# A change to a kernel

A Trainium2 kernel in raw Bass. Each change is traced through the code before it is run; then its result is given, and at the end why.

## The inputs

From the reference program:

~~~python
kernel_name = 'mk_seq_postln_d1_jaxref_r8_8416f4'
_drawn_inputs = setup_inputs
def setup_inputs(seed: int=0):
    np.random.seed(seed)
    _w = jnp.asarray
    def _L0_attn_setup():
        import jax, jax.numpy as jnp
        import numpy as np
        INFTY_APPROX = 1e+30
        ROTARY_BASE = 10000.0
        D_HEAD = 128
        def rope(x, base=ROTARY_BASE):
            *_, length, width = x.shape
            half = width // 2
            positions = jnp.arange(length)[:, None].astype(jnp.float32)
            ang_freqs = jnp.power(base, -jnp.arange(half) / half)[None, :]
            radians = positions * ang_freqs
            cos = jnp.cos(radians).astype(x.dtype)[None, None]
            sin = jnp.sin(radians).astype(x.dtype)[None, None]
            even, odd = jnp.split(x, 2, axis=-1)
            return jnp.concatenate([even * cos - odd * sin, even * sin + odd * cos], axis=-1)
        key = jax.random.key(seed)
        ks = jax.random.split(key, 5)
        B, T, M, H, D = (2, 256, 128, 8, D_HEAD)
        x = jax.random.normal(ks[0], (B, T, M), dtype=jnp.float32)
        scale = M ** (-0.5)
        wq = jax.random.normal(ks[1], (M, H, D), dtype=jnp.float32) * scale
        wk = jax.random.normal(ks[2], (M, H, D), dtype=jnp.float32) * scale
        wv = jax.random.normal(ks[3], (M, H, D), dtype=jnp.float32) * scale
        wo = jax.random.normal(ks[4], (H, D, M), dtype=jnp.float32) * scale
        return {'x': x, 'wq': wq, 'wk': wk, 'wv': wv, 'wo': wo}
    _L0_attn_in = _L0_attn_setup()
    def _L0_ffn_setup():
        import jax, jax.numpy as jnp
        import numpy as np
        EPS = 1e-12
        def rms_norm(t, gamma):
            n = jnp.maximum(jnp.linalg.norm(t, axis=-1, keepdims=True), EPS)
            scale = jnp.sqrt(jnp.asarray(t.shape[-1], t.dtype))
            return t / n * scale * gamma
        key = jax.random.key(seed)
        ks = jax.random.split(key, 4)
        b, s, d = (4, 512, 128)
        e, t = (8, 64)
        hidden = 4 * d
        return {'x': jax.random.normal(ks[0], (b, s, d), dtype=jnp.float32), 'gamma_x': jnp.ones((d,), dtype=jnp.float32), 'gamma_slot': jnp.ones((d,), dtype=jnp.float32), 'slot_embeds': jax.random.normal(ks[1], (e, t, d), dtype=jnp.float32), 'w1': jax.random.normal(ks[2], (d, hidden), dtype=jnp.float32) * (1.0 / np.sqrt(d)), 'w2': jax.random.normal(ks[3], (hidden, d), dtype=jnp.float32) * (1.0 / np.sqrt(hidden))}
    _L0_ffn_in = _L0_ffn_setup()
    _d = {'L0_attn_x': _L0_attn_in['x'], 'L0_attn_wq': _L0_attn_in['wq'], 'L0_attn_wk': _L0_attn_in['wk'], 'L0_attn_wv': _L0_attn_in['wv'], 'L0_attn_wo': _L0_attn_in['wo'], 'L0_ffn_gamma_x': _L0_ffn_in['gamma_x'], 'L0_ffn_gamma_slot': _L0_ffn_in['gamma_slot'], 'L0_ffn_slot_embeds': _L0_ffn_in['slot_embeds'], 'L0_ffn_w1': _L0_ffn_in['w1'], 'L0_ffn_w2': _L0_ffn_in['w2']}
    _x0 = _d['L0_attn_x']
    _d['L0_attn_x'] = jax.random.normal(jax.random.fold_in(jax.random.key(seed), 1), (8, 1024, 128), dtype=_x0.dtype)
    del _x0
    return _d
def setup_inputs(seed=0):
    import zlib
    import numpy as np
    out = dict(_drawn_inputs(seed))
    spreads = {'L0_ffn_gamma_x': (1.0, 0.2), 'L0_ffn_gamma_slot': (1.0, 0.2)}
    factors = {}
    for name, (base, spread) in spreads.items():
        noise = np.random.default_rng([zlib.crc32(name.encode()), seed]).standard_normal(out[name].shape)
        drawn = base * np.exp(spread * noise) if base else spread * noise
        out[name] = jnp.asarray(drawn.astype(out[name].dtype))
    for name, factor in factors.items():
        out[name] = (out[name] * factor).astype(out[name].dtype)
    return out
~~~

## The kernel

This version passes the check below. Parts that the changes do not touch are left out, as marked.

~~~python
from contextlib import ExitStack
import numpy as np
import concourse.bass as bass
from concourse import mybir
P = 128
BANK = 512
ALU = mybir.AluOpType
ACT = mybir.ActivationFunctionType
AX = mybir.AxisListType
F32 = mybir.dt.float32
F32R = mybir.dt.float32r
BF16 = mybir.dt.bfloat16
# ... lines 13 to 19 left out
    def sb(self, name, shape, dt):
        return self.ctx.enter_context(self.nc.sbuf_tensor(name, shape, dt))
    def ps(self, name, shape):
        return self.ctx.enter_context(self.nc.psum_tensor(name, shape, F32))
    def sem(self, name):
        return self.ctx.enter_context(self.nc.semaphore(name))
def matmul_split(pe, out, stat_hi, stat_lo, mov_hi, mov_lo, start, stop):
    pe.matmul(out, stat_hi, mov_hi, start=start, stop=False, skip_group_check=True)
    pe.matmul(out, stat_hi, mov_lo, start=False, stop=False, skip_group_check=True)
    return pe.matmul(out, stat_lo, mov_hi, start=False, stop=stop, skip_group_check=True)
def wait_apart(eng, sem, value, ticks):
    eng.wait_ge(sem, value)
    eng.sem_inc(ticks, 1)
def f32(ap):
    return ap.bitcast(F32)
# ... lines 35 to 42 left out
def prepare_block(nc, x, wq, wk, wv, wo, rope_c, rope_s, kept):
    B, T, M = x.shape
    H = wq.shape[1]
    NT = T // P
    with ExitStack() as ctx:
# ... lines 48 to 75 left out
        def _(act):
# ... lines 77 to 80 left out
            act.activation(kept.x_whole[:, :], ps_x[:, :], ACT.Copy).then_inc(x_copied, 1)
            act.wait_ge(x_copied, 1)
            act.activation(kept.x_t[:, 0, :], kept.x_whole[:, :], ACT.Copy).then_inc(x_hi, 1)
            act.wait_ge(wv_turned, 1)
            act.activation(wv_t[:, :, :], ps_w[:, 0, :].rearrange("p (h m) -> p h m", h=H),
                           ACT.Copy).then_inc(wv_copied, 1)
            act.wait_ge(wvo_made, 1)
            act.activation(kept.wvo[:, :, :], ps_w[:, 1, :].rearrange("p (h m) -> p h m", h=H),
                           ACT.Copy).then_inc(wvo_copied, 1)
        @block.vector
        def _(dve):
            for i, (hi, lo, scale) in enumerate(((WQ_HI, WQ_LO, 1.0 / P), (WK_HI, WK_LO, 1.0))):
                dve.wait_ge(w_landed[i], 16)
                raw = w_raw[:, i, :].rearrange("p (h d) -> p h d", h=H)
                dve.tensor_scalar(kept.w[:, :, hi, :], raw, scale, None, ALU.mult).then_inc(qk_split, 1)
                dve.wait_ge(qk_split, 2 * i + 1)
                dve.scalar_tensor_tensor(kept.w[:, :, lo, :], raw, scale, f32(kept.w[:, :, hi, :]),
                                         ALU.mult, ALU.subtract).then_inc(qk_split, 1)
                if i == 0:
                    dve.wait_ge(x_hi, 1)
                    dve.tensor_tensor(kept.x_t[:, 1, :], kept.x_whole[:, :], f32(kept.x_t[:, 0, :]),
                                      ALU.subtract).then_inc(x_lo, 1)
# ... lines 103 to 119 left out
def rope_tables(T, D):
    half = D // 2
# ... lines 122 to 139 left out
def attention_block(nc, x, kept, y_t, B, H, T):
    NT = T // P
    D = P
# ... lines 143 to 150 left out
    PARTS = ((1, slice(0, T)), (0, slice(6 * P, T)), (0, slice(0, 6 * P)))
    with ExitStack() as ctx:
# ... lines 153 to 168 left out
        neg_max = s.sb("neg_max", [P, 2, NT], F32)
# ... lines 170 to 175 left out
        ps_slot = s.ps("ps_slot", [P, 2, T])
        ps_turn = s.ps("ps_turn", [P, 2, BANK])
        ps_y = s.ps("ps_y", [P, 2, BANK])
# ... lines 179 to 184 left out
        turned = s.sem("turned")
        v_half = s.sem("v_half")
        pv_done = s.sem("pv_done")
        maxed = s.sem("maxed")
# ... lines 189 to 192 left out
        turn_lo = s.sem("turn_lo")
# ... lines 194 to 196 left out
        exped = s.sem("exped")
# ... lines 198 to 203 left out
        def turn_views(bank_no, par, part=0):
            at = 0
            bank = (bank_no + par * NB_TURN) % 2
            for t, j0, j1 in TURN_BANKS[bank_no][1]:
                c = (t % 4) * P
                src = ps_turn[:, bank, at:at + (j1 - j0) * P].rearrange("p (j c) -> p j c", c=P)
                if t < 4:
                    yield pt_low[:, part, j0:j1, c:c + P], src
                elif j0 == 0:
                    yield pt_split[:, part, :, c:c + P], src
# ... lines 214 to 218 left out
        def _(sp):
# ... lines 220 to 228 left out
            def swap(which, raw_count):
                sp.wait_ge(qk_raw, raw_count)
                for half in range(2):
                    sp.dma_start(swapped[which][64 * half:64 * half + 64, :],
                                 unrot[which][64 - 64 * half:128 - 64 * half, :]).then_inc(swap_landed[which], 16)
            sp.sem_inc(w_landed[0], 32)
# ... lines 235 to 240 left out
            def head(b, head_no, par, next_w, new_x):
# ... lines 242 to 246 left out
                else:
                    sp.sem_inc(x_landed[par], 32)
                swap(0, head_no * 2 + 3)
                swap(1, head_no * 2 + 4)
            def batch(b, more):
# ... lines 252 to 259 left out
                else:
                    sp.sem_inc(x_rows_landed, 16)
                sp.wait_ge(y_copied, b + 2)
                sp.dma_start(y_t[b, :, :], y_out[:, :]).then_inc(y_free, 16)
            with sp.Fori(0, B - 2) as b:
                batch(b, True)
            for b in range(B - 2, B):
                batch(b, False)
            sp.wait_ge(y_free, 16 * B + 1)
            for par in range(2):
                sp.wait_ge(w_landed[par], 32 * (B * H // 2 + 1))
                sp.wait_ge(x_landed[par], 32 * (B * H // 2 + 1))
        @block.gpsimd
        def _(pool):
# ... lines 274 to 284 left out
            def mul_cos_k(count):
                wait_apart(pool, qk_raw, count * 2, ticks)
                pool.tensor_tensor(rot[1][:, :], unrot[1][:, :], kept.rope[:, 0, :], ALU.mult).then_inc(cos_made[1], 1)
            def mul_sin(which, count):
                wait_apart(pool, swap_landed[which], count * 32, ticks)
                pool.tensor_tensor(swapped[which][:, :], swapped[which][:, :], kept.rope[:, 1, :],
                                   ALU.mult).then_inc(sin_made[which], 1)
            def norm(head_no, par, slot_no):
                wait_apart(pool, inverted, head_no * 6 + slot_no + 1, ticks)
                for t in SLOT_TILES[slot_no]:
                    tile = probs[:, p_at[t]:p_at[t] + width[t]]
                    pool.tensor_scalar(tile, tile, inv[:, par, stat_col[t]:stat_col[t] + 1], 1.0,
                                       ALU.mult, ALU.mult).then_inc(normed, 1)
# ... lines 298 to 312 left out
            with pool.Fori(0, B) as b:
                wait_apart(pool, x_hi, b + 1, ticks)
                pool.tensor_tensor(kept.x_t[:, 1, :], kept.x_whole[:, :], f32(kept.x_t[:, 0, :]),
                                   ALU.subtract).then_inc(x_lo, 1)
# ... lines 317 to 320 left out
        def _(act):
            def exp(head_no, par, slot_no):
                for i, t in enumerate(SLOT_TILES[slot_no]):
                    c = stat_col[t]
                    act.wait_ge(maxed, head_no * NT + c + 1)
                    src = slot(SCORE_FILLS[slot_no], par)[:, i * BANK:i * BANK + width[t]]
                    last = act.activation(probs[:, p_at[t]:p_at[t] + width[t]], src, ACT.Exp,
                                          bias=neg_max[:, par, c:c + 1], accum_out=sums[:, par, c:c + 1])
                last.then_inc(exped, 1)
            def raw(which, fill_no, fill, par):
                act.wait_ge(filled, fill_no)
                act.activation(unrot[which][:, :], slot(fill, par), ACT.Copy).then_inc(qk_raw, 1)
            def split_hi(part, par, count):
                act.wait_ge(rotated[part], count)
                which, cols = PARTS[part]
                act.activation(qk[par][which][:, 0, cols], rot[which][:, cols], ACT.Copy).then_inc(hi_made[part], 1)
            def split_v_hi(count, fill, par, v_par):
                act.wait_ge(v_half, count)
                act.activation(v_low[v_par][:, 0, :], slot(fill, par)[:, 0:BANK], ACT.Copy).then_inc(v_hi, 1)
            def copy_turn(head_no, par, bank_no):
                act.wait_ge(turned, head_no * NB_TURN + bank_no + 1)
                for dst, src in turn_views(bank_no, par):
                    last = act.activation(dst, src, ACT.Copy)
                last.then_inc(turn_copied, 1)
            act.sem_inc(turn_copied, 2)
            act.sem_inc(y_copied, 1)
# ... lines 347 to 354 left out
            def head(head_no, par):
                nxt = 1 - par
                for part in (K_ALL, Q_FIRST, Q_REST):
                    act.wait_ge(lo_made[part], head_no + 1)
                raw(0, head_no * FILLS + F_Q, F_Q, par)
                raw(1, head_no * FILLS + F_K, F_K, par)
# ... lines 361 to 370 stand in the diff
                copy_turn(head_no, par, 7)
                exp(head_no, par, 4)
                split_hi(K_ALL, nxt, head_no + 2)
                exp(head_no, par, 5)
                copy_turn(head_no, par, 8)
                split_hi(Q_FIRST, nxt, head_no + 2)
                copy_turn(head_no, par, 9)
                copy_turn(head_no, par, 10)
# ... lines 379 to 381 left out
            with act.Fori(0, B) as b:
# ... lines 383 to 385 left out
                for half in range(2):
                    act.activation(kept.x_whole[:, half * BANK:(half + 1) * BANK], ps_turn[:, half, :],
                                   ACT.Copy).then_inc(x_copied, 1)
                act.wait_ge(x_copied, b * 2 + 2)
                act.activation(kept.x_t[:, 0, :], kept.x_whole[:, :], ACT.Copy).then_inc(x_hi, 1)
# ... lines 391 to 395 left out
                act.activation(y_out[:, :].rearrange("p (g c) -> p g c", g=2), ps_y[:, :, :],
                               ACT.Copy).then_inc(y_copied, 1)
        @block.vector
        def _(dve):
            def rowmax(head_no, par, slot_no):
                fill = SCORE_FILLS[slot_no]
                dve.wait_ge(filled, head_no * FILLS + fill)
                for i, t in enumerate(SLOT_TILES[slot_no]):
                    c = stat_col[t]
                    dve.tensor_reduce(neg_max[:, par, c:c + 1], slot(fill, par)[:, i * BANK:i * BANK + width[t]],
                                      AX.X, ALU.max, negate=True).then_inc(maxed, 1)
            def invert(head_no, par, slot_no):
                dve.wait_ge(exped, head_no * 6 + slot_no + 1)
# ... lines 409 to 411 left out
            def mul_cos_q(count):
                dve.wait_ge(qk_raw, count * 2 - 1)
                dve.tensor_tensor(rot[0][:, :], unrot[0][:, :], kept.rope[:, 0, :], ALU.mult).then_inc(cos_made[0], 1)
            def rotate_add(part, count):
                which, cols = PARTS[part]
                dve.wait_ge(cos_made[which], count)
                dve.wait_ge(sin_made[which], count)
                dve.tensor_tensor(rot[which][:, cols], rot[which][:, cols], swapped[which][:, cols],
                                  ALU.add).then_inc(rotated[part], 1)
            def split_lo(part, par, count):
                dve.wait_ge(hi_made[part], count)
                which, cols = PARTS[part]
                dve.tensor_tensor(qk[par][which][:, 1, cols], rot[which][:, cols], f32(qk[par][which][:, 0, cols]),
                                  ALU.subtract).then_inc(lo_made[part], 1)
            def split_turn(head_no, par, bank_no):
                dve.wait_ge(turn_copied, head_no * NB_TURN + (bank_no + 3))
                for (hi, src), (lo, _) in zip(turn_views(bank_no, par, 0), turn_views(bank_no, par, 1)):
                    last = dve.tensor_tensor(lo, src, f32(hi), ALU.subtract)
                last.then_inc(turn_lo, 1)
            def first_tiles(head_no, par, first=False):
                rotate_add(Q_REST, head_no + 1)
                if not first:
                    split_turn(head_no - 1, 1 - par, 9)
                    split_turn(head_no - 1, 1 - par, 10)
# ... lines 436 to 440 left out
            def split_v_lo(count, fill, par, v_par):
                dve.wait_ge(v_hi, count)
                dve.tensor_tensor(v_low[v_par][:, 1, :], slot(fill, par)[:, 0:BANK], f32(v_low[v_par][:, 0, :]),
                                  ALU.subtract).then_inc(v_lo, 1)
            def copy_v_high(fill_count, fill, par, v_par):
                dve.wait_ge(filled, fill_count)
                dve.tensor_copy(v_high[v_par][:, :], slot(fill, par)[:, BANK:T]).then_inc(v_copied, 1)
# ... lines 448 to 454 left out
            dve.sem_inc(turn_lo, 2)
            first_tiles(0, 0, True)
            def head(head_no, par):
                nxt = 1 - par
                mul_cos_q(head_no + 2)
                rowmax(head_no, par, 2)
# ... lines 461 to 469 stand in the diff
                split_turn(head_no, par, 6)
                invert(head_no, par, 4)
                rotate_add(K_ALL, head_no + 2)
# ... lines 473 to 476 left out
                split_turn(head_no, par, 8)
                split_lo(Q_FIRST, nxt, head_no + 2)
                first_tiles(head_no + 1, nxt)
            with dve.Fori(0, B) as b:
# ... lines 481 to 484 left out
        def _(pe):
            INPUTS = [(w_in[i], x_in[i], wvo_in[i][:, :], xw_in[i]) for i in range(2)]
            FIRST = (kept.w[:, 0, :, :], kept.x_t, kept.wvo[:, 0, :], kept.x_whole)
            def project_qk(which, inputs, fill, par):
                hi, lo = ((WQ_HI, WQ_LO), (WK_HI, WK_LO))[which]
                w, xt, _, _ = inputs
                for c in range(2):
                    cols = slice(c * BANK, (c + 1) * BANK)
                    last = matmul_split(pe, slot(fill, par)[:, cols], w[:, hi, :], w[:, lo, :],
                                        xt[:, 0, cols], xt[:, 1, cols], True, True)
                last.then_inc(filled, 1)
            def project_v(inputs, fill, par, half):
                _, _, wvo, xw = inputs
                for t in range(4 * half, 4 * half + 4):
                    cols = slice(t * P, (t + 1) * P)
                    last = pe.matmul(slot(fill, par)[:, cols], xw[:, cols], wvo,
                                     start=True, stop=True)
                last.then_inc((v_half, filled)[half], 1)
            def scores(of_par, slot_no, fill, par):
                q, k = qk[of_par]
                for i, t in enumerate(SLOT_TILES[slot_no]):
                    rows = slice(t * P, (t + 1) * P)
                    for c0 in range(0, width[t], BANK):
                        n = min(BANK, width[t] - c0)
                        out = slot(fill, par)[:, i * BANK + c0:i * BANK + c0 + n]
# ... lines 510 to 519 left out
            def turn(b, head_no, par, slot_no):
                c = max(stat_col[t] for t in SLOT_TILES[slot_no])
                pe.wait_ge(normed, head_no * NT + c + 1)
                if slot_no == 0:
                    pe.wait_ge(x_copied, b * 2 + 2)
                for bank_no, (from_slot, parts) in enumerate(TURN_BANKS):
                    if from_slot != slot_no:
                        continue
                    pe.wait_ge(turn_copied, head_no * NB_TURN + bank_no + 1)
                    if (bank_no - 2) % NB_TURN in SPLIT_BANKS:
                        splits = {0: 1, 1: 2}.get(bank_no) or 3 + SPLIT_BANKS.index(bank_no - 2)
                        pe.wait_ge(turn_lo, head_no * NB_SPLIT + splits)
                    bank, at = (bank_no + par * NB_TURN) % 2, 0
                    for t, j0, j1 in parts:
                        for j in range(j0, j1):
                            last = pe.transpose(ps_turn[:, bank, at:at + P],
                                                probs[:, p_at[t] + j * P:p_at[t] + (j + 1) * P], ident[:, :])
                            at += P
                    last.then_inc(turned, 1)
            def weigh(par, g, j_first, j_end):
                for j in range(j_first, j_end):
                    own = slice(j * P, (j + 1) * P)
                    c0 = max(0, j - 4 * g) * P
                    if j < 4:
                        probs_t = pt_split if g else pt_low
                        last = matmul_split(pe, ps_y[:, g, c0:BANK], v_low[par][:, 0, own], v_low[par][:, 1, own],
                                            probs_t[:, 0, j, c0:BANK], probs_t[:, 1, j, c0:BANK], False, False)
                    else:
                        last = pe.matmul(ps_y[:, g, c0:BANK], v_high[par][:, (j - 4) * P:(j - 3) * P], pt_high[:, j - 4, c0:BANK],
# ... lines 549 to 566 left out
            def head(b, head_no, par, inputs):
# ... lines 568 to 570 left out
                pe.wait_ge(exped, head_no * 6 + 1)
                project_qk(0, INPUTS[nxt], F_Q, par)
                pe.wait_ge(exped, head_no * 6 + 2)
                project_qk(1, INPUTS[nxt], F_K, par)
                pe.wait_ge(qk_raw, head_no * 2 + 3)
                pe.wait_ge(lo_made[Q_REST], head_no + 1)
                scores(par, 2, F_S5, par)
# ... lines 578 to 588 stand in the diff
                pe.wait_ge(v_lo, head_no + 2)
                pe.wait_ge(v_copied, head_no + 2)
                scores(par, 5, F_S32, par)
                pe.wait_ge(turn_copied, head_no * NB_TURN + 2 + BANKS_HIGH)
                pe.wait_ge(turn_lo, head_no * NB_SPLIT + 4 + 2)
                weigh(par, 1, 0, 4)
                turn(b, head_no, par, 4)
                weigh(par, 1, 4, 8)
                turn(b, head_no, par, 5)
                pe.wait_ge(lo_made[K_ALL], head_no + 2)
                pe.wait_ge(lo_made[Q_FIRST], head_no + 2)
                pe.wait_ge(exped, head_no * 6 + 5)
                scores(nxt, 0, F_S7_NEXT, par)
                pe.wait_ge(exped, head_no * 6 + 6)
                scores(nxt, 1, F_S6_NEXT, par)
                pe.wait_ge(turn_copied, head_no * NB_TURN + 2 + NB_TURN)
                pe.wait_ge(turn_lo, head_no * NB_SPLIT + NB_SPLIT + 2)
                weigh(par, 0, 0, 4).then_inc(pv_done, 1)
            with pe.Fori(0, B) as b:
                pe.wait_ge(x_rows_landed, b * 16 + 16)
                pe.wait_ge(turn_copied, b * (H * NB_TURN) + 2)
                pe.wait_ge(turn_lo, b * (H * NB_SPLIT) + 2)
# ... lines 611 to 625 left out
def ffn_block(nc, x, y_t, gamma_x, gamma_slot, slots, w1, w2, out):
    B, T, D = x.shape
    N = slots.shape[0] * slots.shape[1]
    F = w1.shape[1]
    NT, NC, FC = T // P, N // P, F // P
    assert D == P and N == BANK and F == BANK and NT == 8 and B % 2 == 0 and B >= 4
    with ExitStack() as ctx:
        s = Scope(nc, ctx)
        y_in = s.sb("y_in", [P, T], F32)
        x_row = s.sb("x_row1", [P, NT, D], F32)
        res = s.sb("res", [P, NT, D], F32)
        x1 = [s.sb(f"x1_{i}", [P, NT, D], F32) for i in range(2)]
        z_row = [s.sb(f"z_row{i}", [P, NT, D], F32) for i in range(2)]
        z_t = s.sb("z_t", [P, 2, T], F32R)
# ... lines 640 to 650 stand in the diff
        mv = s.sb("mv", [P, 2, NT, 2], F32)
        neg_mean = s.sb("neg_mean", [P, 2, NT], F32)
        rstd = s.sb("rstd", [P, 2, NT], F32)
# ... lines 654 to 657 left out
        neg_max = s.sb("neg_max1", [P, 4 + NT], F32)
# ... lines 659 to 664 left out
        w2_in = s.sb("w2_in", [P, FC, D], F32)
        w1_s = s.sb("w1_s", [P, 2, F], F32R)
        se_raw = s.sb("se_raw", [P, NC, D], F32)
        se_sq = s.sb("se_sq", [P, NC, D], F32)
        se_row = s.sb("se_row", [P, NC, D], F32)
        se_t = s.sb("se_t", [P, 2, N], F32R)
        ps_slot = s.ps("ps_slot1", [P, 2, T])
        ps_turn = s.ps("ps_turn1", [P, 2, BANK])
        ps_acc = s.ps("ps_acc", [P, 2, BANK])
        w_landed, in_landed = s.sem("w_landed1"), s.sem("in_landed_f")
        consts, setup, se_norm = s.sem("consts1"), s.sem("setup"), s.sem("se_norm")
# ... lines 676 to 692 stand in the diff
        def slot(fill):
            return ps_slot[:, (fill - 1) % 2, :]
        def count(b, fill):
            return b * FFN_FILLS + (2 + fill)
        def row_tile(i, k):
            src = slot(F_ROWS[k])
# ... lines 699 to 710 stand in the diff
        @block.sync
        def _(sp):
            def load(b):
# ... lines 714 to 729 left out
            with sp.Fori(1, B - 2) as b:
# ... lines 731 to 733 left out
            for b in range(B - 3, B):
                store(b)
            sp.wait_ge(out_free, 16 * B + 1)
        @block.gpsimd
        def _(pool):
# ... lines 739 to 741 left out
            pool.sem_inc(out_made, 1)
# ... lines 743 to 747 left out
            def step(ins, base):
# ... lines 749 to 751 left out
            def mean_rstd(which, base):
                step(pool.tensor_scalar(neg_mean[:, which, :], mv[:, which, :, 0], -1.0, 1.0, ALU.mult, ALU.mult), base)
                step(pool.tensor_scalar(power[:, which, :], mv[:, which, :, 1], LN_EPS, 1.0, ALU.add, ALU.mult), base)
                step(pool.tensor_tensor(rstd[:, which, :], power[:, which, :], minus_half[:, :], ALU.pow), base)
            def first_norm(stats_count, base):
                wait_apart(pool, stats_b, stats_count, ticks)
                mean_rstd(0, base)
                step(pool.tensor_tensor(rms[:, :], mv[:, 0, :, 1], rstd[:, 0, :], ALU.mult), base)
                step(pool.tensor_tensor(rms[:, :], rms[:, :], rstd[:, 0, :], ALU.mult), base)
                step(pool.tensor_scalar(rms[:, :], rms[:, :], 1e-24 / D, 1.0, ALU.max, ALU.mult), base)
                step(pool.tensor_tensor(rms[:, :], rms[:, :], minus_half[:, :], ALU.pow), base)
                pool.tensor_tensor(z_scale[:, :], rms[:, :], rstd[:, 0, :], ALU.mult).then_inc(norm1_known, 1)
# ... lines 764 to 766 left out
            def output_rows(b):
                wait_apart(pool, out_free, b * 16 + 1, ticks)
                for t in range(NT):
                    pool.tensor_scalar(out_row[:, t, :], res2[:, t, :], neg_mean[:, 1, t:t + 1],
                                       rstd[:, 1, t:t + 1], ALU.add, ALU.mult).then_inc(out_made, 1)
            def norm_rows(b, i):
                wait_apart(pool, inverted, b * 12 + i + 1, ticks)
                _, row = row_tile(i, 0)
                pool.tensor_scalar(row, row, inv[:, i:i + 1], 1.0, ALU.mult, ALU.mult).then_inc(normed, 1)
            pool.wait_ge(setup, NC)
            step(pool.tensor_scalar(rms[:, 0:NC], rms[:, 0:NC], 1e-24, 1.0, ALU.max, ALU.mult), 0)
            step(pool.tensor_tensor(rms[:, 0:NC], rms[:, 0:NC], minus_half[:, 0:NC], ALU.pow), 0)
            for c in range(NC):
                last = pool.tensor_scalar(se_row[:, c, :], se_raw[:, c, :], rms[:, c:c + 1], float(D) ** 0.5,
                                          ALU.mult, ALU.mult)
# ... lines 782 to 785 left out
            def batch(b, par, first, ahead):
                base = 0 if first else (b - 1) * per_batch
                if not first:
# ... lines 789 to 795 left out
                if not first:
# ... lines 797 to 799 left out
                if not first:
                    output_rows(b - 1)
            batch(0, 0, True, True)
            with pool.Fori(0, B // 2 - 1) as pair:
                batch(pair * 2 + 1, 1, False, True)
                batch(pair * 2 + 2, 0, False, True)
            batch(B - 1, 1, False, False)
            second_norm(B - 1, (B - 2) * per_batch)
            output_rows(B - 1)
        @block.scalar
        def _(act):
            def exp(b, k):
                for i in ROW_TILES[k]:
                    act.wait_ge(maxed, b * 12 + i + 1)
# ... lines 814 to 877 stand in the diff
            for c in range(NC):
                dve.tensor_tensor_reduce(se_sq[:, c, :], se_raw[:, c, :], se_raw[:, c, :], 1.0, 0.0,
                                         ALU.mult, ALU.add, rms[:, c:c + 1]).then_inc(setup, 1)
            dve.tensor_tensor(gamma_both[:, :], gammas[:, 0:1], gammas[:, 1:2], ALU.mult).then_inc(setup, 1)
            dve.tensor_copy(w1_s[:, 0, :], w1_raw[:, :]).then_inc(setup, 1)
            def add1(fill_count, fill, adds):
                dve.wait_ge(in_landed, adds * 32)
                dve.wait_ge(filled, fill_count)
# ... lines 886 to 892 stand in the diff
                                  x1[par][:, :, :], ALU.add).then_inc(added2, 1)
            def row_stats(which, adds):
                src, added, tiles_done, done = ((res, added1, stats_a, stats_b), (res2, added2, stats2_a, stats2_b))[which]
                dve.wait_ge(added, adds)
# ... lines 897 to 899 left out
                wait_apart(dve, tiles_done, adds, dve_ticks)
# ... lines 901 to 903 left out
            def z_rows(par, adds):
                dve.wait_ge(norm1_known, adds)
                for t in range(NT):
                    last = dve.tensor_scalar(z_row[par][:, t, :], res[:, t, :], neg_mean[:, 0, t:t + 1],
                                             z_scale[:, t:t + 1], ALU.add, ALU.mult)
                last.then_inc(z_made, 1)
            def x1_rows(par, tiles):
                for t in tiles:
                    last = dve.tensor_scalar(x1[par][:, t, :], res[:, t, :], neg_mean[:, 0, t:t + 1],
                                             rstd[:, 0, t:t + 1], ALU.add, ALU.mult)
                last.then_inc(x1_made, 1)
            def split_zt(splits, fill):
                dve.wait_ge(zt_hi, splits)
                dve.tensor_tensor(z_t[:, 1, :], slot(fill), f32(z_t[:, 0, :]), ALU.subtract).then_inc(zt_lo, 1)
            def rowmax(b, k):
                dve.wait_ge(filled, count(b, F_ROWS[k]))
                for i in ROW_TILES[k]:
                    src, _ = row_tile(i, k)
                    dve.tensor_reduce(neg_max[:, i:i + 1], src, AX.X, ALU.max, negate=True).then_inc(maxed, 1)
            def invert(b, k):
# ... lines 924 to 937 stand in the diff
                                  ALU.mult).then_inc(slot_in_hi, 1)
# ... lines 939 to 947 stand in the diff
            dve.tensor_tensor(w1_s[:, 1, :], w1_raw[:, :], f32(w1_s[:, 0, :]), ALU.subtract).then_inc(setup, 1)
            dve.wait_ge(turned, 1)
# ... lines 950 to 981 stand in the diff
                if ahead:
                    row_stats(0, b + 2)
# ... lines 984 to 1000 stand in the diff
            with dve.Fori(0, B // 2 - 1) as pair:
# ... lines 1002 to 1008 stand in the diff
        def _(pe):
            pe.wait_ge(consts, 3)
            def transposes(dst, src, done):
                for t in range(NT):
                    last = pe.transpose(dst(t), src[:, t * P:(t + 1) * P], ident[:, :])
                last.then_inc(done, 1)
            def in_slot(fill):
                return lambda t: slot(fill)[:, t * P:(t + 1) * P]
            def rows(k):
                for i in ROW_TILES[k]:
                    dst, _ = row_tile(i, k)
                    if i < 4:
                        own = slice(i * P, (i + 1) * P)
                        for c in range(2):
                            cols = slice(c * BANK, (c + 1) * BANK)
                            last = matmul_split(pe, dst[:, cols], se_t[:, 0, own], se_t[:, 1, own],
                                                z_t[:, 0, cols], z_t[:, 1, cols], True, True)
                    else:
                        own = slice((i - 4) * P, (i - 3) * P)
                        last = matmul_split(pe, dst, z_t[:, 0, own], z_t[:, 1, own],
                                            se_t[:, 0, :], se_t[:, 1, :], True, True)
                last.then_inc(filled, 1)
            def turn(b, k):
# ... lines 1032 to 1043 stand in the diff
                                            row[:, (blocks + j) * P:(blocks + j + 1) * P], ident[:, :])
                    last.then_inc(turned, 1)
            def sum_slots(par, tiles):
                for t in tiles:
# ... lines 1048 to 1068 stand in the diff
                    last = matmul_split(pe, slot(fill)[:, i * BANK:(i + 1) * BANK], w1_s[:, 0, own], w1_s[:, 1, own],
                                        slot_in[:, 0, :], slot_in[:, 1, :], True, True)
                last.then_inc(filled, 1)
            def z_transposes(par, fill):
# ... lines 1073 to 1077 left out
            for c in range(NC):
                last = pe.transpose(ps_turn[:, 0, c * P:(c + 1) * P], se_row[:, c, :], ident[:, :])
            last.then_inc(turned, 1)
            pe.wait_ge(z_made, 1)
            z_transposes(0, F_ZT)
# ... lines 1083 to 1096 stand in the diff
                turn(b, 1)
# ... lines 1098 to 1112 stand in the diff
                rows(4)
# ... lines 1114 to 1121 stand in the diff
                turn(b, 4)
                pe.wait_ge(exped, b * 8 + 5)
                rows(6)
                sum_slots(par, range(NT // 2, NT)).then_inc(slots_summed, 1)
                turn(b, 5)
                pe.wait_ge(exped, b * 8 + 6)
                rows(7)
                pe.wait_ge(slot_in_lo, b + 1)
                pe.wait_ge(exped, b * 8 + 7)
                hidden(F_H01, 0)
                turn(b, 6)
                pe.wait_ge(exped, b * 8 + 8)
                hidden(F_H23, 1)
                turn(b, 7)
# ... lines 1136 to 1140 left out
                for n in range(NC):
                    own = slice(n * P, (n + 1) * P)
                    for c in range(FC):
                        last = pe.matmul(ps_acc[:, 1, own], hid[:, c, own], w2_in[:, c, :],
                                         start=c == 0, stop=c == FC - 1)
                last.then_inc(proc_summed, 1)
            batch(0, 0, True, True)
            with pe.Fori(0, B // 2 - 1) as pair:
# ... lines 1149 to 1157 stand in the diff
    y_t = nc.dram_tensor("y_t", (B, M, T), F32, kind="Internal").ap()
    with ExitStack() as ctx:
        kept = Kept(Scope(nc, ctx), H, T)
        prepare_block(nc, x, wq, wk, wv, wo, rope_c, rope_s, kept)
        attention_block(nc, x, kept, y_t, B, H, T)
# ... lines 1163 to 1178 left out
~~~

## The check

Each version is built for the chip and then run in the instruction-level simulator with its race detector on. The run must end, and the outputs must be finite and agree with the reference within bounds. A version can fail by a data race, a semaphore race, a deadlock, NaN or inf, wrong values, a read of memory that it has not written, or a refusal by the build. The simulator fills memory that was never written with NaN and refuses most reads of bytes that still belong to an earlier tile.

## Change 1, to the kernel above

~~~diff
--- before.py
+++ after.py
@@ -361,10 +361,10 @@
                 copy_turn(head_no, par, 0)
                 exp(head_no, par, 2)
                 copy_turn(head_no, par, 1)
+                copy_turn(head_no, par, 2)
+                copy_turn(head_no, par, 3)
                 exp(head_no, par, 3)
                 split_v_hi(head_no + 2, F_V, par, nxt)
-                copy_turn(head_no, par, 2)
-                copy_turn(head_no, par, 3)
                 copy_turn(head_no, par, 4)
                 copy_turn(head_no, par, 5)
                 copy_turn(head_no, par, 6)
@@ -461,9 +461,9 @@
                 split_turn(head_no, par, 0)
                 invert(head_no, par, 2)
                 rowmax(head_no, par, 3)
+                split_turn(head_no, par, 2)
                 invert(head_no, par, 3)
                 split_v_lo(head_no + 2, F_V, par, nxt)
-                split_turn(head_no, par, 2)
                 split_turn(head_no, par, 4)
                 copy_v_high(head_no * FILLS + F_V, F_V, par, nxt)
                 rowmax(head_no, par, 4)
@@ -578,11 +578,11 @@
                 turn(b, head_no, par, 0)
                 pe.wait_ge(qk_raw, head_no * 2 + 4)
                 scores(par, 3, F_S4, par)
+                turn(b, head_no, par, 1)
                 pe.wait_ge(exped, head_no * 6 + 3)
                 project_v(INPUTS[nxt], F_V, par, 0)
-                turn(b, head_no, par, 1)
+                turn(b, head_no, par, 2)
                 project_v(INPUTS[nxt], F_V, par, 1)
-                turn(b, head_no, par, 2)
                 pe.wait_ge(exped, head_no * 6 + 4)
                 scores(par, 4, F_S10, par)
                 turn(b, head_no, par, 3)
@@ -640,11 +640,10 @@
         rows_n = s.sb("rows_n", [P, 4, T], F32)
         rows_s = s.sb("rows_s", [P, 4, N], F32)
         disp = s.sb("disp", [P, NT, N], F32)
-        comb = s.sb("comb", [P, 2, NC, T], F32R)
+        comb = s.sb("comb", [P, NC, T], F32)
         slot_in = s.sb("slot_in", [P, 2, N], F32R)
         hid = s.sb("hid", [P, FC, N], F32)
-        proc = s.sb("proc", [P, 2, NC * D], F32R)
-        o_t = s.sb("o_t", [P, T], F32)
+        proc = s.sb("proc", [P, NC * D], F32)
         res2 = s.sb("res2", [P, NT, D], F32)
         out_row = s.sb("out_row", [P, NT, D], F32)
         stats = s.sb("stats", [P, 2, NT, 6], F32)
@@ -676,17 +675,18 @@
         ticks, dve_ticks = s.sem("ticks1"), s.sem("dve_ticks")
         filled, turned = s.sem("filled1"), s.sem("turned1")
         slots_summed, proc_summed = s.sem("slots_summed"), s.sem("proc_summed")
-        out_summed, out_turned = s.sem("out_summed"), s.sem("out_turned")
+        out_summed = s.sem("out_summed")
         maxed, inverted = s.sem("maxed1"), s.sem("inverted1")
         added1, added2 = s.sem("added1"), s.sem("added2")
         stats_a, stats_b = s.sem("stats_a"), s.sem("stats_b")
         z_made, x1_made = s.sem("z_made"), s.sem("x1_made")
         stats2_a, stats2_b = s.sem("stats2_a"), s.sem("stats2_b")
-        disp_dve, turn_lo, zt_lo = s.sem("disp_dve"), s.sem("turn_lo1"), s.sem("zt_lo")
-        slot_in_hi, slot_in_lo, proc_lo = s.sem("slot_in_hi"), s.sem("slot_in_lo"), s.sem("proc_lo")
-        exped, disp_act, turn_hi = s.sem("exped1"), s.sem("disp_act"), s.sem("turn_hi1")
+        se_split, zt_lo = s.sem("se_split"), s.sem("zt_lo")
+        slot_in_hi, slot_in_lo = s.sem("slot_in_hi"), s.sem("slot_in_lo")
+        exped = s.sem("exped1")
+        copied = [s.sem("copied_act"), s.sem("copied_dve")]
         zt_hi, gelued = s.sem("zt_hi"), s.sem("gelued")
-        proc_hi, o_copied = s.sem("proc_hi"), s.sem("o_copied")
+        proc_copied = s.sem("proc_copied")
         normed = s.sem("normed1")
         ln_step, norm1_known = s.sem("ln_step"), s.sem("norm1_known")
         out_made, out_free = s.sem("out_made"), s.sem("out_free")
@@ -699,12 +699,12 @@
             if i < 4:
                 return src, rows_n[:, i, :]
             return src[:, (i % 2) * BANK:(i % 2 + 1) * BANK], rows_s[:, i % 4, :]
-        def disp_view(bank_no):
-            c, half = bank_no // 2, bank_no % 2
-            return disp[:, 4 * half:4 * half + 4, c * P:(c + 1) * P]
-        def comb_view(bank_no, part):
+        def turn_dst(bank_no):
+            if bank_no < 8:
+                c, half = bank_no // 2, bank_no % 2
+                return disp[:, 4 * half:4 * half + 4, c * P:(c + 1) * P]
             t = bank_no - 8
-            return comb[:, part, :, t * P:(t + 1) * P]
+            return comb[:, :, t * P:(t + 1) * P]
         def turn_src(bank_no):
             return ps_turn[:, bank_no % 2, :].rearrange("p (j c) -> p j c", c=P)
         block = ctx.enter_context(nc.Block())
@@ -814,64 +814,52 @@
                     src, row = row_tile(i, k)
                     last = act.activation(row, src, ACT.Exp, bias=neg_max[:, i:i + 1], accum_out=sums[:, i:i + 1])
                 last.then_inc(exped, 1)
-            def wait_turned(b, bank_no):
+            def copy_turn(b, bank_no):
                 act.wait_ge(turned, b * 16 + (bank_no + 2))
-            def copy_disp(b, bank_no):
-                wait_turned(b, bank_no)
-                act.activation(disp_view(bank_no), turn_src(bank_no), ACT.Copy).then_inc(disp_act, 1)
-            def split_comb(b, step):
-                for bank_no in (2 * step, 2 * step + 1):
-                    wait_turned(b, bank_no)
-                    act.activation(comb_view(bank_no, 0), turn_src(bank_no), ACT.Copy).then_inc(turn_hi, 1)
+                act.activation(turn_dst(bank_no), turn_src(bank_no), ACT.Copy).then_inc(copied[0], 1)
             def split_zt(fill_count, fill):
                 act.wait_ge(filled, fill_count)
                 act.activation(z_t[:, 0, :], slot(fill), ACT.Copy).then_inc(zt_hi, 1)
-            def split_proc(b):
+            def copy_proc(b):
                 act.wait_ge(proc_summed, b + 1)
-                act.activation(proc[:, 0, :], ps_acc[:, 1, :], ACT.Copy).then_inc(proc_hi, 1)
-            def copy_out(b, half):
-                act.wait_ge(out_summed, b * 2 + (half + 1))
-                act.activation(o_t[:, half * BANK:(half + 1) * BANK], ps_acc[:, half, :], ACT.Copy).then_inc(o_copied, 1)
+                act.activation(proc[:, :], ps_acc[:, 1, :], ACT.Copy).then_inc(proc_copied, 1)
             def gelu(b, fill, half):
                 act.wait_ge(filled, count(b, fill))
                 for i in range(2):
                     act.activation(hid[:, 2 * half + i, :], slot(fill)[:, i * BANK:(i + 1) * BANK],
                                    ACT.Gelu).then_inc(gelued, 1)
+            act.sem_inc(copied[0], 1)
             split_zt(2, F_ZT)
             def batch(b, first, ahead):
                 if not first:
-                    split_proc(b - 1)
+                    copy_proc(b - 1)
                 exp(b, 0)
                 exp(b, 1)
-                if not first:
-                    copy_out(b - 1, 0)
-                copy_disp(b, 0)
-                copy_disp(b, 2)
+                copy_turn(b, 0)
+                copy_turn(b, 2)
                 exp(b, 2)
                 exp(b, 3)
-                if not first:
-                    copy_out(b - 1, 1)
-                copy_disp(b, 4)
-                copy_disp(b, 6)
+                copy_turn(b, 4)
+                copy_turn(b, 6)
                 exp(b, 4)
                 exp(b, 5)
-                split_comb(b, 4)
+                copy_turn(b, 8)
+                act.wait_ge(turned, b * 16 + (9 + 2))
                 exp(b, 6)
-                split_comb(b, 5)
+                copy_turn(b, 10)
+                act.wait_ge(turned, b * 16 + (11 + 2))
                 exp(b, 7)
                 gelu(b, F_H01, 0)
-                split_comb(b, 6)
+                copy_turn(b, 12)
                 gelu(b, F_H23, 1)
-                split_comb(b, 7)
+                copy_turn(b, 14)
                 if ahead:
                     split_zt(count(b, F_ZT), F_ZT)
             batch(0, True, True)
             with act.Fori(1, B - 1) as b:
                 batch(b, False, True)
             batch(B - 1, False, False)
-            split_proc(B - 1)
-            copy_out(B - 1, 0)
-            copy_out(B - 1, 1)
+            copy_proc(B - 1)
         @block.vector
         def _(dve):
             dve.wait_ge(w_landed, 80)
@@ -886,7 +874,7 @@
                 dve.tensor_tensor(res[:, :, :], slot(fill).rearrange("p (t m) -> p t m", m=D), x_row[:, :, :],
                                   ALU.add).then_inc(added1, 1)
             def add2(par, adds):
-                dve.wait_ge(out_turned, adds)
+                dve.wait_ge(out_summed, adds)
                 dve.wait_ge(x1_made, adds * 2)
                 dve.wait_ge(out_made, (adds - 1) * NT + 1)
                 dve.tensor_tensor(res2[:, :, :], ps_acc[:, :, :].rearrange("p h (t m) -> p (h t) m", m=D),
@@ -924,14 +912,9 @@
                 dve.wait_ge(exped, b * 8 + (k + 1))
                 i, n = ROW_TILES[k][0], len(ROW_TILES[k])
                 dve.reciprocal(inv[:, i:i + n], sums[:, i:i + n]).then_inc(inverted, n)
-            def copy_disp(b, bank_no):
+            def copy_turn(b, bank_no):
                 dve.wait_ge(turned, b * 16 + (bank_no + 2))
-                dve.tensor_copy(disp_view(bank_no), turn_src(bank_no)).then_inc(disp_dve, 1)
-            def split_comb(b, step):
-                for bank_no in (2 * step, 2 * step + 1):
-                    dve.wait_ge(turn_hi, b * 8 + (bank_no - 8 + 1))
-                    dve.tensor_tensor(comb_view(bank_no, 1), turn_src(bank_no), f32(comb_view(bank_no, 0)),
-                                      ALU.subtract).then_inc(turn_lo, 1)
+                dve.tensor_copy(turn_dst(bank_no), turn_src(bank_no)).then_inc(copied[1], 1)
             def split_slot_in(b):
                 dve.wait_ge(slots_summed, b + 1)
                 dve.tensor_scalar(slot_in[:, 0, :], ps_acc[:, 0, :], gammas[:, 0:1], None,
@@ -939,9 +922,6 @@
                 dve.wait_ge(slot_in_hi, b + 1)
                 dve.scalar_tensor_tensor(slot_in[:, 1, :], ps_acc[:, 0, :], gammas[:, 0:1],
                                          f32(slot_in[:, 0, :]), ALU.mult, ALU.subtract).then_inc(slot_in_lo, 1)
-            def split_proc(b):
-                dve.wait_ge(proc_hi, b + 1)
-                dve.tensor_tensor(proc[:, 1, :], ps_acc[:, 1, :], f32(proc[:, 0, :]), ALU.subtract).then_inc(proc_lo, 1)
             add1(1, F_TOKENS, 1)
             row_stats(0, 1)
             dve.wait_ge(setup, NC + 2)
@@ -950,32 +930,29 @@
             dve.tensor_scalar(se_t[:, 0, :], ps_turn[:, 0, :], gamma_both[:, 0:1], None, ALU.mult).then_inc(setup, 1)
             dve.wait_ge(setup, NC + 4)
             dve.scalar_tensor_tensor(se_t[:, 1, :], ps_turn[:, 0, :], gamma_both[:, 0:1], f32(se_t[:, 0, :]),
-                                     ALU.mult, ALU.subtract).then_inc(turn_lo, 1)
-            dve.memset(neg_max[:, :], 0.0).then_inc(turn_lo, 1)
-            dve.wait_ge(turn_lo, 2)
+                                     ALU.mult, ALU.subtract).then_inc(se_split, 1)
+            dve.sem_inc(copied[1], 1)
             z_rows(0, 1)
             split_zt(1, F_ZT)
             def batch(b, par, first, ahead):
-                if not first:
-                    split_proc(b - 1)
                 rowmax(b, 0)
                 rowmax(b, 1)
                 invert(b, 0)
                 x1_rows(par, range(NT // 2))
                 invert(b, 1)
                 x1_rows(par, range(NT // 2, NT))
-                copy_disp(b, 1)
+                copy_turn(b, 1)
                 rowmax(b, 2)
-                copy_disp(b, 3)
+                copy_turn(b, 3)
                 invert(b, 2)
                 rowmax(b, 3)
                 invert(b, 3)
-                copy_disp(b, 5)
+                copy_turn(b, 5)
                 if not first:
                     add2(1 - par, b)
                 if ahead:
                     add1(count(b, F_TOKENS), F_TOKENS, b + 2)
-                copy_disp(b, 7)
+                copy_turn(b, 7)
                 rowmax(b, 4)
                 rowmax(b, 5)
                 invert(b, 4)
@@ -984,17 +961,17 @@
                 invert(b, 5)
                 if not first:
                     row_stats(1, b)
-                split_comb(b, 4)
+                copy_turn(b, 9)
                 rowmax(b, 6)
                 invert(b, 6)
                 split_slot_in(b)
                 rowmax(b, 7)
-                split_comb(b, 5)
+                copy_turn(b, 11)
                 invert(b, 7)
                 if ahead:
                     z_rows(1 - par, b + 2)
-                split_comb(b, 6)
-                split_comb(b, 7)
+                copy_turn(b, 13)
+                copy_turn(b, 15)
                 if ahead:
                     split_zt(b + 2, F_ZT)
             batch(0, 0, True, True)
@@ -1002,7 +979,6 @@
                 batch(pair * 2 + 1, 1, False, True)
                 batch(pair * 2 + 2, 0, False, True)
             batch(B - 1, 1, False, False)
-            split_proc(B - 1)
             add2(1, B)
             row_stats(1, B)
         @block.tensor
@@ -1032,12 +1008,7 @@
                 for bank_no in (2 * k, 2 * k + 1):
                     i, blocks = (k, bank_no % 2 * 4) if k < 4 else (bank_no - 4, 0)
                     pe.wait_ge(normed, b * 12 + (i + 1))
-                    if bank_no < 2:
-                        pe.wait_ge(turn_lo, b * 8 + (bank_no + 1))
-                    elif bank_no < 10:
-                        pe.wait_ge((disp_act, disp_dve)[bank_no % 2], b * 4 + bank_no // 2)
-                    else:
-                        pe.wait_ge(turn_lo, b * 8 + (bank_no - 10 + 3))
+                    pe.wait_ge(copied[bank_no % 2], b * 8 + (bank_no // 2 + 1))
                     _, row = row_tile(i, k)
                     for j in range(4):
                         last = pe.transpose(ps_turn[:, bank_no % 2, j * P:(j + 1) * P],
@@ -1048,21 +1019,17 @@
                     last = pe.matmul(ps_acc[:, 0, :], z_row[par][:, t, :], disp[:, t, :],
                                      start=t == 0, stop=t == NT - 1, skip_group_check=True)
                 return last
-            def sum_out(half):
-                cols = slice(half * BANK, (half + 1) * BANK)
-                for c in range(NC):
-                    own = slice(c * P, (c + 1) * P)
-                    last = matmul_split(pe, ps_acc[:, half, :], proc[:, 0, own], proc[:, 1, own],
-                                        comb[:, 0, c, cols], comb[:, 1, c, cols], c == 0, c == NC - 1)
-                last.then_inc(out_summed, 1)
-            def out_half(b, half):
+            def sum_out(b, half):
                 if half == 0:
-                    pe.wait_ge(proc_lo, b + 1)
-                    pe.wait_ge(turn_lo, b * 8 + 10)
-                sum_out(half)
-            def turn_out(b):
-                pe.wait_ge(o_copied, b * 2 + 2)
-                transposes(lambda t: ps_acc[:, t // 4, t % 4 * P:(t % 4 + 1) * P], o_t, out_turned)
+                    pe.wait_ge(proc_copied, b + 1)
+                    pe.wait_ge(copied[0], b * 8 + 9)
+                    pe.wait_ge(copied[1], b * 8 + 9)
+                for t in range(4 * half, 4 * half + 4):
+                    for c in range(NC):
+                        last = pe.matmul(ps_acc[:, half, t % 4 * P:(t % 4 + 1) * P], comb[:, c, t * P:(t + 1) * P],
+                                         proc[:, c * P:(c + 1) * P], start=c == 0, stop=c == NC - 1)
+                if half == 1:
+                    last.then_inc(out_summed, 1)
             def hidden(fill, half):
                 for i in range(2):
                     own = slice((2 * half + i) * P, (2 * half + i + 1) * P)
@@ -1083,14 +1050,14 @@
             def batch(b, par, first, ahead):
                 pe.wait_ge(zt_lo, b + 1)
                 if first:
-                    pe.wait_ge(turn_lo, 2)
+                    pe.wait_ge(se_split, 1)
                     pe.wait_ge(added1, 1)
                 rows(0)
                 if not first:
                     pe.wait_ge(gelued, b * FC)
                 rows(1)
                 if not first:
-                    out_half(b - 1, 0)
+                    sum_out(b - 1, 0)
                 turn(b, 0)
                 pe.wait_ge(exped, b * 8 + 1)
                 rows(2)
@@ -1098,15 +1065,14 @@
                 pe.wait_ge(exped, b * 8 + 2)
                 rows(3)
                 if not first:
-                    out_half(b - 1, 1)
+                    sum_out(b - 1, 1)
                 turn(b, 2)
-                if not first:
-                    turn_out(b - 1)
                 pe.wait_ge(exped, b * 8 + 3)
                 if ahead:
                     pe.wait_ge(in_landed, b * 32 + 64)
                     transposes(in_slot(F_TOKENS), y_in, filled)
                 else:
+                    pe.wait_ge(maxed, b * 12 + 4)
                     pe.sem_inc(filled, 1)
                 turn(b, 3)
                 pe.wait_ge(exped, b * 8 + 4)
@@ -1114,8 +1080,8 @@
                 if ahead:
                     pe.wait_ge(added1, b + 2)
                 rows(5)
-                pe.wait_ge(disp_act, b * 4 + 4)
-                pe.wait_ge(disp_dve, b * 4 + 4)
+                pe.wait_ge(copied[0], b * 8 + 5)
+                pe.wait_ge(copied[1], b * 8 + 5)
                 if not first:
                     pe.wait_ge(added2, b)
                 sum_slots(par, range(NT // 2))
@@ -1149,9 +1115,8 @@
                 batch(pair * 2 + 1, 1, False, True)
                 batch(pair * 2 + 2, 0, False, True)
             batch(B - 1, 1, False, False)
-            out_half(B - 1, 0)
-            out_half(B - 1, 1)
-            turn_out(B - 1)
+            sum_out(B - 1, 0)
+            sum_out(B - 1, 1)
 def build(nc, x, wq, wk, wv, wo, gamma_x, gamma_slot, slots, w1, w2, rope_c, rope_s, out):
     B, T, M = x.shape
     H = wq.shape[1]
~~~

### Trace

1. The diff in order.
   - Attention, ACT: `copy_turn` 2 and 3 move ahead of `exp(…, 3)` and `split_v_hi` (ps_turn, pt buffers, `turn_copied`).
   - Attention, DVE: `split_turn(…, 2)` moves ahead of `invert(…, 3)` and `split_v_lo` (`turn_lo`).
   - Attention, PE: turn 1 moves ahead of the `exped` +3 wait and V half 0; turn 2 moves ahead of V half 1.
   - FFN buffers: `comb` and `proc` become single F32; `o_t` goes.
   - FFN semaphores: `copied[0]`, `copied[1]`, `se_split`, `proc_copied` replace the disp/turn/proc/o ones; `out_turned` goes.
   - FFN ACT and DVE: one copy per turn bank, even on ACT and odd on DVE; the memset of `neg_max` goes.
   - FFN PE: `sum_out` yields token rows directly; `turn_out` goes; a `maxed` wait precedes `sem_inc(filled, 1)`.

2. Attention, cycle question. Take head 0, with both `turn_copied` and `turn_lo` seeded to 2. TURN_BANKS is left out. The split calls (0, 2, 4, 6, 8, 9, 10) and the block counts suggest banks 0,1 for slot 0, 2,3 for slot 1, 4,5 for slot 2 and 6,7 for slot 3.
   - Turn 1, bank 2 needs `turn_copied` 3 (copy 0) and `turn_lo` 3 (split 0). Bank 3 needs 4 (copy 1).
   - ACT reaches copy 1 after `exp 2`, which needs rowmax 2. DVE issues rowmax 2 before split 0, and PE issued scores 2 before turn 0. That part does not loop.
   - ACT copies 2 and 3 wait for turn 1, which now follows scores 3 directly. Scores 3 waits only for `qk_raw` head*2+4, made by `raw(1)` ahead of copy 0.

3. The remaining chain of that head.
   - `exp 3` needs rowmax 3, which DVE issues before split 2. Split 2 needs copy 2 (turn_copied 5), and copy 2 no longer sits behind `exp 3`. Closed.
   - `split_v_hi` waits `v_half`; PE half 0 waits only `exped` +3, that is `exp 2`.
   - Turn 2, bank 4 needs copy 2 and `turn_lo` 4, which is split 2, issued before `invert 3`. Bank 5 needs copy 3. Its normed slot 2 comes from `invert 2`, issued before rowmax 3.
   - DVE split 4 needs copy 4, after turn 2. `copy_v_high` needs `filled` F_V, from half 1 after turn 2. No edge runs back from half 1 to turn 2.
   - Scores 4 then needs `exped` +4, from `exp 3`. Turn 3 needs split 4 and copy 4, both reachable.
   - Pool's order and the invert of slots 0 and 1 are left out. The printed start of the DVE head has no invert 0 or 1, so these belong in `first_tiles`, before the head.

4. Does the move disturb counts or buffers? Copies still run 0, 1, 2, … on ACT and splits 0, 2, 4 on DVE, so each numeric wait names the same event. Turns do not touch `filled`, so F_V keeps its number. Copy 2 overwrites pt tiles which the former head's `weigh` read; copy 2 waits `turned` of an instruction later on PE than that weigh, and the Trainium skill's TensorE page says matmuls complete in program order. The two V halves write different PSUM banks, so ACT reading the first during PE's write of the second is no collision. SP's load waits are left out.

5. FFN `copied` counts. Each side is seeded with 1 and adds 8 a batch. `turn` waits `b*8 + (bank_no // 2 + 1)`.
   - Batch 0: bank 0 waits 1, bank 2 waits 2 (copy 0), bank 14 waits 8 (copies 0 to 12). Batch 3, bank 1: 25 = 1+24. The last batch follows the same formula.
   - Is bank 0 of batch 0 free after the slot-embedding transposes, when ACT's seed says nothing about DVE's read? `pe.wait_ge(se_split, 1)` in the first batch precedes rows(0), and it is the second DVE reader's completion; the first reader was awaited by `setup` NC+4. This closes the seed, and also makes both halves of `se_t` and `w1_s` ready.
   - disp readers wait b*8+5 on each side: four copies plus the seed. comb readers wait b*8+9: all eight.

6. rows_s reuse. `exp 6` overwrites rows_s 0 and 1 (i = 8, 9), last read by banks 8 and 9; ACT no longer copies bank 9. The added `act.wait_ge(turned, b * 16 + (9 + 2))` covers it. `exp 7` overwrites 2 and 3, read by banks 10 and 11; `11 + 2` covers it. Next batch, `exp 4` follows copy 14 of this batch (banks 12, 13 done), and `exp 5` follows next batch's copy 0, which implies bank 15.

7. FFN cycles, later half.
   - Bank 11 needs copy 9, which DVE issues before rowmax 6; PE rows(6) precedes turn 5.
   - `invert 6` needs `exp 6`, which needs only banks 8 and 9 turned. Rowmax 7 needs rows(7) after turn 5; copy 11 follows.
   - Bank 13 needs copy 11. Bank 14 needs ACT copy 12, after gelu of F_H01, whose `hidden` precedes turn 6. Bank 15 needs copy 13, after `z_rows`. All advance.

8. Does `sum_out` give the right values and shape? `hid[:, c, own]` is stationary for proc, so proc chunk n holds slots on partitions and D in columns. `comb[:, c, t*P:…]` holds slots by tokens. The product is tokens by D at `ps_acc[:, half, t%4*P…]`, exactly what add2's `"p h (t m) -> p (h t) m"` wants. Both operands are F32, 128 columns. Per token tile the flag is `start=c == 0`. By the PSUM page this clears written bits over the bank but leaves data, and every earlier tile's group has already stopped. Nothing is added to a closed tile later.

9. ps_acc and proc hazards. `copy_proc(b-1)` waits `proc_summed` b, issued by PE after the previous `sum_out` read proc. sum_out half 0 waits `proc_copied`, so bank 1 has been read before half 1 writes it. Bank 0 was read by split_slot_in, and PE passed `slot_in_lo`. add2(b) waits `out_summed` b, one increment per batch on the last matmul of half 1; in-order completion covers half 0. PE then waits `added2` before `sum_slots`. The next comb write needs bank 8 turned, which PE issues after both halves.

10. Removed items. `neg_max` columns 0 to 11 are all written by rowmax before each exp, through `maxed`; the memset fed nothing else. In the last batch, `sem_inc(filled, 1)` could outrun rows(3)'s completion increment now that the out-turn wait is gone. The wait `maxed` b*12+4 requires rowmax 3, which requires rows(3) landed. DVE reaches that rowmax before anything needing the increment, so the added wait cannot lock. Lines left out could still name a removed semaphore; nothing printed does.

11. Weighing: every printed dependency closes, and SBUF use falls. The riskiest new access is PE overwriting ps_turn bank 0 in batch 0 on ACT's bare seed, closed by `pe.wait_ge(se_split, 1)`. Second is `exp 6` over rows_s, closed by the added turned wait. What stays open is Pool and SP order in unprinted attention lines. The forecast is that the version will pass.

Verdict before the run: it passes the check (chance of passing: 88 in 100).

### Result

The version passed the check.

## Why change 1 passed

A near version failed with a semaphore race:

~~~text
SemaphoreRace: PE (I-4228) increments semaphore 165:filled1 from 90 to 91 and is not ordered after DVE (I-3171)'s wait for it >= 90, which can be met by PE (I-4198) (incremented it to 90) and also by this update: on hardware the wait may pass after either.
~~~

From that version to this one:

~~~diff
--- before.py
+++ after.py
@@ -1073,4 +1073,5 @@
                     transposes(in_slot(F_TOKENS), y_in, filled)
                 else:
+                    pe.wait_ge(maxed, b * 12 + 4)
                     pe.sem_inc(filled, 1)
                 turn(b, 3)
~~~

The near version broke at the last batch's `pe.sem_inc(filled, 1)`, which stands in for the token transposes. `rows(3)` increments `filled` when its last matmul completes. The PSUM page says semaphore ops are sequencer instructions, which wait only for dispatch, so the bare increment could land first.

Before change 1, `turn_out(b - 1)` stood between them. Its `o_copied` wait needed `copy_out(b - 1, 1)`, which ACT issued after `exp(b, 3)`, hence after rowmax 3 had passed its own `filled` wait. Change 1 removes that chain; neither `turn(b, 2)` nor the `exped` wait for `exp(b, 2)` covers `rows(3)`.

The near version lacks the replacement. Its message names the PE increments 89 to 90 and 90 to 91, and DVE's wait for 90. These are likely `rows(3)`, the bare `sem_inc` and rowmax 3: two setup fills, seven batches of twelve, then the fourth, make 90.

`pe.wait_ge(maxed, b * 12 + 4)` closes it. Row groups 0 to 3 hold one tile each, so the fourth `maxed` increment of the batch is rowmax 3, issued after its `filled` wait. The rule behind the message: an increment that a wait does not count but could be met by must be ordered after that wait or after the increments that the wait counts.

On a chip. No chip run of this version is shown, and a pass in the simulator leaves that open.

The trace in hindsight. The forecast was right. Step 10 decided it: it saw that "the out-turn wait is gone" and closed the increment with `maxed`. Step 11 then ranked ps_turn and rows_s as riskier and left this out, though the near run failed here.

Step 7 is false in "which needs only banks 8 and 9 turned": `exp 6` also waits `maxed` b*12+9 and b*12+10 from rowmax 6, and follows copy 8 on ACT. Its no-cycle finding stands, since rowmax 6 precedes `invert 6`.

Step 10 is false in "the memset fed nothing else": its `.then_inc(turn_lo, 1)` also made the second count that `pe.wait_ge(turn_lo, 2)` and `dve.wait_ge(turn_lo, 2)` needed. Its finding stands, since change 1 replaces `pe.wait_ge(turn_lo, 2)` with `pe.wait_ge(se_split, 1)` and drops `dve.wait_ge(turn_lo, 2)` together with the memset.

Step 2's bank-to-slot table and step 3's placing of inverts 0 and 1 in `first_tiles` are guesses over left-out lines; step 4 leaves SP's waits open. The pass settles the Pool and SP doubts for the simulator only.

To carry over. When a change removes a wait ahead of a bare `sem_inc`, trace whether that wait also ordered it after the previous matmul's completion increment or after its waiter, and find the line that now does so.
